# A change to a kernel

A Trainium2 kernel in raw Bass. Each change is traced through the code before it is run; then its result is given, and at the end why.

## The inputs

From the reference program:

~~~python
kernel_name = 'mk_gnn_resnorm_d4_gnn_r16_6ea98e'
~~~

The reference program's inputs, by name, type and shape:

~~~text
x: float32 [6250, 256]
src: int32 [100000]
dst: int32 [100000]
edge_weight: float32 [100000]
edge_weight1: float32 [100000, 1]
L0_gnn_W: float32 [512, 256]
L0_gnn_b: float32 [256]
L1_gnn_W1: float32 [256, 256]
L1_gnn_att_src1: float32 [4, 64]
L1_gnn_att_dst1: float32 [4, 64]
L1_gnn_b1: float32 [256]
L1_gnn_W2: float32 [256, 64]
L1_gnn_att_src2: float32 [1, 64]
L1_gnn_att_dst2: float32 [1, 64]
L1_gnn_b2: float32 [64]
L1_gnn_Wf: float32 [64, 256]
L1_gnn_bf: float32 [256]
L2_gnn_weight: float32 [256, 256]
L2_gnn_bias: float32 [256]
L3_gnn_W1: float32 [256, 256]
L3_gnn_b1: float32 [256]
L3_gnn_W2: float32 [256, 256]
L3_gnn_b2: float32 [256]
L3_gnn_W3: float32 [256, 256]
L3_gnn_b3: float32 [256]
L3_gnn_mw1: float32 [1, 8]
L3_gnn_mb1: float32 [8]
L3_gnn_mw2: float32 [8, 1]
L3_gnn_mb2: float32 [1]
~~~

## The kernel

This version passes the check below. Parts that the changes do not touch are left out, as marked.

~~~python
import itertools
import math
from collections import namedtuple
from contextlib import ExitStack, contextmanager
import numpy as np
import concourse.bass as bass
from concourse import mybir
P = 128
RING = 16
HALF = RING // 2
BUFS = 4
BATCH = 4
ONEHOTS = 8
AHEAD = 16
WITHIN = 2
COPIES = 4
# ... lines 17 to 34 left out
    blocks = 2 * math.ceil((nodes + P) / P / 2)
# ... lines 36 to 42 left out
    g.rows = math.ceil(g.nodes / P)
# ... lines 44 to 60 left out
def tiles_of(stack, nc):
    def sbuf(name, shape, dtype=FP32):
        return stack.enter_context(nc.sbuf_tensor(f"{name}_{nc.next_id()}", shape, dtype))
    def psum(name, shape=(P, 512), dtype=FP32):
        return stack.enter_context(nc.psum_tensor(f"{name}_{nc.next_id()}", list(shape), dtype))
    return sbuf, psum
def aggregate(nc, g, table, features, weights, heads, first_pass, softmax=False):
# ... lines 68 to 72 left out
    loops = g.tiles // RING
    with ExitStack() as stack:
        sbuf, psum = tiles_of(stack, nc)
        rows = sbuf("rows", [P, RING, table.shape[1]])
# ... lines 77 to 279 left out
def copy_sums(block, act, s, j, b, runs, zeros):
# ... lines 281 to 287 left out
    block.nc.scalar.copy(here, zeros).then_inc(s.cleared, 1)
class ScaledBlock:
    names = ("loaded", "own_loaded", "turned", "left_ready", "multiplied", "used", "finished", "stored")
# ... lines 291 to 294 left out
        self.own_rows, self.left = sbuf("own_rows", [P, g.features]), sbuf("left", [P, 2, P])
        self.biased, self.out = sbuf("biased", [P, g.features]), sbuf("out", [P, g.features])
        self.turned, self.product = psum("turned"), psum("product")
    def sync_start(self, sync, s):
        sync.dma_start(self.own_rows[:], self.own[0:P, :]).then_inc(s.own_loaded, 16)
        sync.dma_start(self.factor[:], by_rows(self.factor_dram)).then_inc(s.loaded, 16)
        sync.dma_start(self.bias[:], on_all(self.bias_dram)).then_inc(s.loaded, 16)
        sync.sem_inc(s.stored, 16)
    def sync(self, sync, s, j, b, following):
        if following is not None:
            sync.wait_ge(s.turned, j + 2)
            sync.dma_start(self.own_rows[:], self.own[nodes_of(following), :]).then_inc(s.own_loaded, 16)
# ... lines 307 to 313 stand in the diff
        pe.wait_ge(s.loaded, 32)
    def pe_first(self, pe, s, j, b, runs):
        matmul, identity = self.nc.tensor.matmul, self.g.identity[:]
        pe.wait_ge(s.own_loaded, j * 16 + 16)
        pe.wait_ge(s.added, runs)
        pe.wait_ge(s.left_ready, j + 1)
        for c in range(2):
            to = by_chunk(self.turned)[:, c, :]
            matmul(to, self.own_rows[:, c * P:(c + 1) * P], identity, start=c == 0, stop=False)
            done = matmul(to, identity, self.g.acc[:, c, nodes_of(b)], start=False, stop=c == 1)
        done.then_inc(s.turned, 1)
    def pe_second(self, pe, s, j, b):
# ... lines 326 to 334 left out
    def act_first(self, act, s, j, b, runs, zeros):
# ... lines 336 to 338 left out
        self.nc.scalar.copy(self.g.acc[:, :, nodes_of(b)], zeros).then_inc(s.cleared, 1)
    def act_second(self, act, s, j, b):
        act.wait_ge(s.used, j + 2)
        act.wait_ge(s.stored, j * 16 + 16)
# ... lines 343 to 356 left out
class WeightedBlock:
    names = ("loaded", "sums_ready", "multiplied", "used", "turned", "x_ready", "left_ready", "projected", "biased",
             "finished", "stored", "kept", *Normalised.names)
# ... lines 360 to 364 left out
        self.sums, self.left = sbuf("sums", [P, 2, P]), sbuf("left", [P, 2, P])
        self.biased_rows = sbuf("biased", [P, g.features])
        self.out = sbuf("out", [P, g.features])
        self.product, self.turned, self.projected = psum("product"), psum("turned"), psum("projected")
        self.normalised = Normalised(nc, g, sbuf)
    def sync_start(self, sync, s):
        for n, (tile, dram) in enumerate(zip((self.factor, self.bias, self.next_factor, self.next_bias), self.drams)):
            sync.dma_start(tile[:], on_all(dram) if n % 2 else by_rows(dram)).then_inc(s.loaded, 16)
        sync.sem_inc(s.stored, 16)
    def sync(self, sync, s, b, final=False):
        sync.wait_ge(s.x_ready, b + 2)
        sync.dma_start(self.keep[nodes_of(b), :], x_of(self.g, b)).then_inc(s.kept, 16)
# ... lines 377 to 384 stand in the diff
        pe.sem_inc(s.projected, 1)
        pe.wait_ge(s.loaded, 64)
    def pe_first(self, pe, s, b, runs):
        matmul, to = self.nc.tensor.matmul, self.product[:, 0:self.g.features]
        pe.wait_ge(s.used, b + 1)
        pe.wait_ge(s.sums_ready, b + 1)
        for c in range(2):
            matmul(to, self.sums[:, c, :], self.factor[:, c, :], start=c == 0, stop=False)
        matmul(to, self.g.identity[:], x_of(self.g, b), start=False, stop=True).then_inc(s.multiplied, 1)
    def pe_second(self, pe, s, b):
        pe.wait_ge(s.normal_ready, b + 1)
        pe.wait_ge(s.left_ready, b + 1)
# ... lines 397 to 412 left out
    def act_first(self, act, s, b, runs, zeros):
        copy_sums(self, act, s, b, b, runs, zeros)
        self.normalised.act(act, s, b)
    def act_second(self, act, s, b):
# ... lines 417 to 423 left out
        act.wait_ge(s.stored, b * 16 + 16)
# ... lines 425 to 446 left out
class LastBlock:
    names = ("own_loaded", "sums_ready", "multiplied", "used", "kept", *Normalised.names)
# ... lines 449 to 455 left out
    def sync_start(self, sync, s):
        sync.dma_start(self.own_rows[:], self.own[0:P, :]).then_inc(s.own_loaded, 16)
        sync.sem_inc(s.kept, 16)
    def sync(self, sync, s, j, b, following):
        if following is not None:
            sync.wait_ge(s.multiplied, j + 2)
            sync.dma_start(self.own_rows[:], self.own[nodes_of(following), :]).then_inc(s.own_loaded, 16)
        count = min(P, max(0, self.g.nodes - b * P))
        if count:
            sync.wait_ge(s.normal_ready, j + 1)
            sync.dma_start(self.output[nodes_of(b, count), :], self.normalised.normal[0:count, :]
                           ).then_inc(s.kept, 16)
    def sync_end(self, sync, s):
        sync.wait_ge(s.kept, 16 * (math.ceil(self.g.nodes / P) + 1))
# ... lines 470 to 484 left out
    def act_first(self, act, s, j, b, runs, zeros):
        copy_sums(self, act, s, j, b, runs, zeros)
# ... lines 487 to 491 left out
    def dve_first(self, dve, s, j, b):
        x = x_of(self.g, b)
        dve.wait_ge(s.kept, self.stores_before(j) * 16 + 16)
# ... lines 495 to 502 left out
def edge_pass(nc, g, table, weights, kind, **fields):
    loops, batches = g.tiles // RING, RING // BATCH
    with ExitStack() as stack:
        sbuf, psum = tiles_of(stack, nc)
        rows = sbuf("rows", [P, RING, g.features])
        onehots = sbuf("onehots", [P, AHEAD, P])
        index = sbuf("index", [P, RING], INT32)
        zeros = sbuf("zeros", [P, 2, P])
        banks = [psum(f"bank{h}") for h in range(2)]
        ends = kind(nc, g, sbuf, psum, **fields)
        gathered_names = [f"gathered{k}" for k in range(RING)]
        with phase(nc, "index_ready", "issued", "landed", "onehot_ready", "summed", "added", "cleared",
# ... lines 515 to 519 left out
                    for k in range(RING):
                        if k % HALF == 0:
                            pool.wait_ge(s.index_ready, i * 2 + (k // HALF + 1))
                        if k % BATCH == 0:
                            pool.wait_ge(s.summed, i * batches + (k // BATCH + 1))
                            pool.sem_inc(s.issued, 1)
                        nc.gpsimd.indirect_dma_start(
                            rows[:, k, :], None, table,
                            bass.IndirectOffsetOnAxis(ap=index[:, k:k + 1], axis=0),
                        ).then_inc(gathered[k], 16)
            @block.sync
            def _(sync):
# ... lines 532 to 539 stand in the diff
                def next_indices(i, half):
                    for k in range(half * HALF, (half + 1) * HALF):
                        act.wait_ge(gathered[k], i * 16 + 16)
                    act.sem_inc(s.landed, 1)
                    nc.scalar.copy(index[:, half * HALF:(half + 1) * HALF],
                                   g.source[:, bass.ds(i * RING + (RING + half * HALF), HALF)]
                                   ).then_inc(s.index_ready, 1)
                for half in range(2):
                    nc.scalar.copy(index[:, half * HALF:(half + 1) * HALF],
                                   g.source[:, half * HALF:(half + 1) * HALF]).then_inc(s.index_ready, 1)
                ends.act_start(act, s)
                act.wait_ge(s.cleared, 1)
                for i in range(WITHIN):
                    next_indices(i, 0)
                    next_indices(i, 1)
                with act.Fori(WITHIN, loops) as i:
                    ends.act_first(act, s, i - WITHIN, i * 2 + 2, zeros[:])
# ... lines 557 to 563 stand in the diff
            def _(pe):
                pe.sem_inc(s.summed, batches)
                def multiply(i, k):
                    h, first, final = k // HALF, k % HALF == 0, k % HALF == HALF - 1
                    if first:
                        pe.wait_ge(s.added, i * 2 + (h + 1))
                    pe.wait_ge(gathered[k], i * 16 + 16)
                    if k % BATCH == 0:
                        pe.wait_ge(s.onehot_ready, i * batches + (k // BATCH + 1))
                    for c in range(2):
                        done = nc.tensor.matmul(by_chunk(banks[h])[:, c, :], rows[:, k, c * P:(c + 1) * P],
                                                onehots[:, k, :], start=first and c == 0, stop=final and c == 1)
                    if k % BATCH == BATCH - 1:
                        done.then_inc(s.summed, 1)
                for i in range(WITHIN):
                    for k in range(RING):
                        multiply(i, k)
                ends.pe_start(pe, s)
                with pe.Fori(WITHIN, loops) as i:
                    for k in range(RING):
                        multiply(i, k)
                        if k == 3:
                            ends.pe_first(pe, s, i - WITHIN, i * 2 + 2)
                        if k == 9:
# ... lines 588 to 594 stand in the diff
            @block.vector
            def _(dve):
                def make(i, half):
                    for k in range(half * HALF, (half + 1) * HALF):
                        if k % BATCH == 0:
                            dve.wait_ge(s.summed, i * batches + (k // BATCH + 1))
                        tile = bass.ds(i * RING + k, 1)
                        made = nc.vector.tensor_scalar(onehots[:, k, :], g.iota[:], g.half_offset[:, tile],
                                                       weights[:, 0, tile], ALU.is_equal, ALU.mult)
                        if k % BATCH == BATCH - 1:
                            made.then_inc(s.onehot_ready, 1)
                def add(h, base, summed, before):
# ... lines 607 to 621 left out
                    if b is not None:
                        dve.wait_ge(s.cleared, b + 2)
                    add(0, base[1], i * batches + (batches + HALF // BATCH), i * 2 + 2)
                    if b is not None:
                        ends.dve_second(dve, s, b)
                nc.vector.memset(zeros[:], 0.0).then_inc(s.cleared, 1)
                nc.vector.memset(banks[1][:, 0:2 * P], 0.0).then_inc(s.added, 1)
                for i in range(WITHIN):
                    turn(i, bases(i))
                ends.dve_start(dve, s)
                with dve.Fori(WITHIN, loops) as i:
                    turn(i, bases(i), i - WITHIN)
# ... lines 634 to 645 stand in the diff
        free = lowest - 1
        gap = GROUP_TURNS // len(these)
        for at, b in enumerate(these):
            turns[n * GROUP_TURNS + 1 + at * gap].append(b)
    final = list(range(free, g.untouched - 1, -1))
    for at, b in enumerate(final):
        turns[g.turns - 1 - at].append(b)
    rest = list(range(g.turns - WITHIN, min(free + 1, g.untouched)))
    return turns, rest
def dense_pass(nc, g, table, weights, kind, **fields):
    loops, batches = g.turns, RING // BATCH
    steps_of_group = g.rows
# ... lines 658 to 680 left out
    with ExitStack() as stack:
        sbuf, psum = tiles_of(stack, nc)
        rows = sbuf("rows", [P, RING, g.features])
        onehots = sbuf("onehots", [P, AHEAD, P])
        index = sbuf("index", [P, RING], INT32)
        zeros = g.ahead[:].rearrange("p (c n) -> p c n", n=P)
# ... lines 687 to 691 left out
        ends = kind(nc, g, sbuf, psum, **fields)
        gathered_names = [f"gathered{k}" for k in range(RING)]
        with phase(nc, "index_ready", "issued", "landed", "onehot_ready", "summed", "added", "cleared",
# ... lines 695 to 739 left out
            def _(act):
# ... lines 741 to 747 left out
                def first(j, b, runs):
                    if group_of(b):
                        act.wait_ge(s.group_added, group_of(b))
                    ends.act_first(act, s, j, b, runs, zeros)
# ... lines 752 to 821 left out
            def _(dve):
# ... lines 823 to 850 left out
                nc.vector.memset(zeros, 0.0).then_inc(s.cleared, 1)
# ... lines 852 to 877 left out
class AttentionBlock:
# ... lines 879 to 954 left out
    def act_clear(self, act, s, b, zeros):
# ... lines 956 to 960 left out
        self.nc.scalar.copy(self.g.acc[0:self.lanes, 0:self.chunks, nodes_of(b)],
                            zeros[0:self.lanes, 0:self.chunks, :]).then_inc(s.cleared, 1)
# ... lines 963 to 1006 left out
                                     ).then_inc(s.divided, 1)
class FirstAttentionBlock(AttentionBlock):
    names = ("stored", *AttentionBlock.names)
    def __init__(self, nc, g, sbuf, psum, own, features, heads, feature_bias, factor, store):
        super().__init__(nc, g, sbuf, psum, own, features, heads, feature_bias, True)
        self.factor, self.store, self.columns = factor, store, store.shape[1]
        self.out = sbuf("out", [P, self.columns])
    def sync_begin(self, sync, s):
        self.sync_start(sync, s)
        sync.sem_inc(s.stored, 16)
    def sync_store(self, sync, s, b):
# ... lines 1018 to 1024 stand in the diff
        pe.wait_ge(s.used, b + 1)
        for c in range(self.chunks):
            done = self.nc.tensor.matmul(self.product[:, 0:self.columns], self.left[:, c, :],
                                         self.factor[:, c, 0:self.columns], start=c == 0,
                                         stop=c == self.chunks - 1)
        done.then_inc(s.multiplied, 1)
    def act_begin(self, act, s):
        self.act_start(act, s)
        act.sem_inc(s.used, 1)
        act.wait_ge(s.loaded, 16 * self.chunks)
    def act_late(self, act, s, b):
        act.wait_ge(s.multiplied, b + 2)
        act.wait_ge(s.stored, b * 16 + 16)
# ... lines 1038 to 1047 left out
class SecondAttentionBlock(AttentionBlock):
    names = ("kept", "x_ready", *AttentionBlock.names, *Normalised.names)
    def __init__(self, nc, g, sbuf, psum, own, features, heads, feature_bias, factor, bias, store):
        super().__init__(nc, g, sbuf, psum, own, features, heads, feature_bias, False)
        self.factor_dram, self.bias_dram, self.store = factor, bias, store
        self.factor, self.bias = sbuf("factor", [features, g.features]), sbuf("bias", [P, g.features])
        self.normalised = Normalised(nc, g, sbuf)
    def sync_begin(self, sync, s):
        self.sync_start(sync, s)
        sync.dma_start(self.factor[:], self.factor_dram).then_inc(s.loaded, 16)
        sync.dma_start(self.bias[:], on_all(self.bias_dram)).then_inc(s.loaded, 16)
        sync.sem_inc(s.kept, 16)
    def sync_store(self, sync, s, b):
# ... lines 1061 to 1067 stand in the diff
    def pe_third(self, pe, s, b):
        to = self.product[:, 0:self.g.features]
        pe.wait_ge(s.left_ready, b + 2)
        pe.wait_ge(s.used, b + 1)
        self.nc.tensor.matmul(to, self.left[:, 0, :], self.factor[:], start=True, stop=False)
        self.nc.tensor.matmul(to, self.g.identity[:], x_of(self.g, b), start=False, stop=True
                              ).then_inc(s.multiplied, 1)
    def act_begin(self, act, s):
        self.act_start(act, s)
        act.sem_inc(s.x_ready, 1)
        act.wait_ge(s.loaded, 48)
    def act_late(self, act, s, b):
# ... lines 1080 to 1088 left out
    def dve_late(self, dve, s, b):
        dve.wait_ge(s.x_ready, b + 1)
        dve.wait_ge(s.kept, b * 16 + 16)
# ... lines 1092 to 1100 left out
def attention_pass(nc, g, table, kind, inside, **fields):
    loops, batches, per_half = g.tiles // RING, RING // BATCH, HALF // BATCH
    with ExitStack() as stack:
        sbuf, psum = tiles_of(stack, nc)
        ends = kind(nc, g, sbuf, psum, own=table, **fields)
        features, heads, chunks, width = ends.features, ends.heads, ends.chunks, ends.width
        share, lanes, folded = features // heads, ends.lanes, ends.folded
        rows = sbuf("rows", [P, RING, table.shape[1]])
# ... lines 1109 to 1113 left out
        zeros = sbuf("zeros", [P, 2, P])
# ... lines 1115 to 1127 left out
        with phase(nc, "index_ready", "issued", "landed", "onehot_ready", "summed", "added", "cleared", "scaled",
# ... lines 1129 to 1147 left out
            def _(sync):
# ... lines 1149 to 1162 left out
                for n in range(2):
                    load_half(0, n)
                ends.sync_begin(sync, s)
                for n in range(2, 4):
                    load_half(0, n)
                for i in range(WITHIN + 1):
                    if i == WITHIN:
                        ends.sync_own(sync, s, 0)
                    load_half(i, 4)
                    load_half(i, 5)
                with sync.Fori(WITHIN + 1, loops - 1) as i:
                    ends.sync_own(sync, s, i - WITHIN)
# ... lines 1175 to 1185 stand in the diff
                def exponentials(i, batch):
                    act.wait_ge(s.exponent_ready, i * batches + (batch + 1))
                    nc.scalar.activation(weight_bank[:, batch, :, :], exponent[:, batch, :, :], ACT.Exp
                                         ).then_inc(s.weight_ready, 1)
                    kept = (rows[:, batch * BATCH:(batch + 1) * BATCH, features:features + 1] if folded
                            else edge_weight[:, batch, :, :])
                    nc.scalar.activation(kept, exponent[:, batch, :, :], ACT.Exp).then_inc(s.weight_kept, 1)
                    if batch % 2 == 1:
                        at = batch // 2 * HALF
                        nc.scalar.copy(index[:, at:at + HALF], g.source[:, bass.ds(i * RING + (RING + at), HALF)]
                                       ).then_inc(s.index_ready, 1)
                def turn(i, b=None, late=None):
# ... lines 1198 to 1204 left out
                    if b is not None:
                        ends.act_clear(act, s, b, zeros)
                    if late is not None:
                        ends.act_late(act, s, late)
                    exponentials(i, 3)
                    if late is not None:
                        ends.act_later(act, s, late)
                for half in range(2):
                    nc.scalar.copy(index[:, half * HALF:(half + 1) * HALF],
                                   g.source[:, half * HALF:(half + 1) * HALF]).then_inc(s.index_ready, 1)
                for i in range(WITHIN):
                    turn(i)
                ends.act_begin(act, s)
                act.wait_ge(s.cleared, 1)
# ... lines 1219 to 1231 stand in the diff
                pe.sem_inc(s.summed, batches)
                def shares(i, n):
                    if not inside:
                        return
                    h = n % 2
                    pe.wait_ge(s.from_window_ready, i * 2 + (n + 1))
                    pe.wait_ge(share_loaded[h], i * 16 + 16 * (n // 2 + 1))
                    if not (isinstance(i, int) and 2 * i + n < 2):
                        pe.wait_ge(s.exponent_ready, i * batches + (n - 1) * per_half)
                    for k in range(HALF):
                        done = nc.tensor.matmul(share_banks[h][:, k, :], from_window[:, h, k, :],
                                                window_share[:, h, :], start=True, stop=True)
# ... lines 1244 to 1264 left out
                        if k % HALF == BATCH - 1:
                            shares(i, k // HALF + 1)
                        if late is not None and k == 2:
                            ends.pe_third(pe, s, late)
                        if b is not None and k == 7:
                            ends.pe_first(pe, s, b, i * 2 + 2)
                        if b is not None and k == 13:
                            ends.pe_second(pe, s, b)
                shares(0, 0)
                for i in range(WITHIN):
                    turn(i)
                ends.pe_start(pe, s)
# ... lines 1277 to 1285 stand in the diff
            def _(dve):
                def exponents(i, batch):
                    slots = slice(batch * BATCH, (batch + 1) * BATCH)
                    for k in range(slots.start, slots.stop):
                        dve.wait_ge(gathered[k], i * 16 + 16)
                    if inside:
                        dve.wait_ge(s.shared, i * 2 + (batch // per_half + 1))
                        at = batch % per_half * BATCH
                        d = share_banks[batch // per_half][:, at:at + BATCH, :]
                    else:
                        d = g.alpha[:, 0:heads, bass.ds(i * RING + batch * BATCH, BATCH)].rearrange("p h i -> p i h")
                    to, rest = exponent[:, batch, :, :], bound[:]
# ... lines 1298 to 1358 left out
                nc.vector.memset(zeros[:], 0.0).then_inc(s.cleared, 1)
                for n in range(2):
                    turned_onehots(0, n)
                if not folded and inside:
                    nc.vector.memset(g.z, 0.0)
                nc.vector.memset(banks[1][:, 0:(chunks + 1) * P], 0.0).then_inc(s.added, 1)
                ends.dve_prepare(dve, s)
                for i in range(WITHIN):
                    turn(i)
                turn(WITHIN, 0)
                with dve.Fori(WITHIN + 1, loops) as i:
                    turn(i, i - WITHIN, i - (WITHIN + 1))
# ... lines 1371 to 1381 stand in the diff
        sbuf, psum = tiles_of(stack, nc)
        x_window = sbuf("x_window", [P, 2, g.features])
        source_row = sbuf("source_row", [P, 2, HALF, P], INT32)
        values = sbuf("values", [P, 2, HALF, 3])
        onehots = sbuf("onehots", [P, BUFS, P])
        same_source = sbuf("same_source", [P, BUFS, P])
        scrap = sbuf("scrap", [P, HALF, P])
        repeats = sbuf("repeats", [P, 2, HALF])
        moved = sbuf("moved", [P, 2, HALF])
        index = sbuf("index", [P, 2, HALF], INT32)
        cross = sbuf("cross", [P, BUFS, P])
        rows = sbuf("rows", [P, HALF, g.features])
# ... lines 1394 to 1404 left out
        with phase(nc, "kept", "x_loaded0", "x_loaded1", "row_loaded0", "row_loaded1", "own", "index_ready",
# ... lines 1406 to 1410 left out
            def _(pool):
                if first_pass:
                    pool.wait_ge(g.support_zeroed, 16 * 2 * HALF)
                for slot in range(HALF):
                    for part in range(2):
                        pool.dma_start(spare[slot, part], zeros[:, 0:P]).then_inc(scattered[slot], 16)
# ... lines 1417 to 1431 left out
                        ).then_inc(scattered[k % HALF], 16)
                for slot in range(HALF):
                    pool.wait_ge(scattered[slot], 16 * (g.tiles // HALF + 2))
                pool.wait_ge(s.index_ready, g.tiles // HALF + 1)
            @block.sync
            def _(sync):
                later, fifth = [], g.blocks // 5
                if first_pass:
                    x_rows = g.x_dram.rearrange("(b p) f -> p b f", p=P)
                    later += [(g.x[:, b:b + fifth, :], x_rows[:, b:b + fifth, :]) for b in range(0, g.blocks, fifth)]
                    for n, dram in scratch.items():
                        target = dram.rearrange("(p i) v -> p (i v)", p=P)
# ... lines 1444 to 1449 stand in the diff
                    if not first_pass:
                        return
                    sync.wait_ge(s.tail_used, i + 1)
                    sync.dma_start(tail_row[:], g.key_row[0:1, bass.ds(i * (TAIL_BATCH * P), width)]
                                   .to_broadcast([P, width])).then_inc(s.tail_loaded, 16)
                matrix_steps = g.matrix.rearrange("(i q p n) a -> p i q (n a)", i=g.tiles // RING, p=P, n=GROUP)
                def zero(i, q):
                    if first_pass:
                        sync.dma_start(matrix_steps[:, bass.ds(i, 1), q, :].rearrange("p i n -> p (i n)"),
                                       zeros[:, 0:GROUP]).then_inc(g.matrix_zeroed, 16)
                def loads(i):
                    tail(i)
# ... lines 1462 to 1473 left out
                for i, (out, in_) in enumerate(later):
                    loads(i)
                    sync.dma_start(out, in_).then_inc(s.kept, 16)
                with sync.Fori(len(later), g.tiles // RING) as i:
                    loads(i)
                if later:
                    sync.wait_ge(s.kept, 16 * len(later))
# ... lines 1481 to 1642 left out
def write_matrix(nc, g, pool, first, count):
    for n in range(first, first + count):
        at = g.turns * RING - g.tail + n
        nc.gpsimd.indirect_dma_start(
            g.matrix, bass.IndirectOffsetOnAxis(ap=g.matrix_index[:, at:at + 1], axis=0),
            g.matrix_value[:, at:at + 1], None,
            bounds_check=g.matrix.shape[0] - 1, oob_is_err=False).then_inc(g.matrix_written, 16)
# ... lines 1650 to 1697 left out
def set_up(nc, g, t, support, zeros):
    with ExitStack() as stack:
# ... lines 1700 to 1719 left out
        tail_dst, later = sbuf("tail_dst", [P, tail_tiles]), sbuf("later", [P, tail_tiles])
# ... lines 1721 to 1726 left out
        hid = t.L3_gnn_mw2.shape[0]
        with phase(nc, "loaded", "iota", "own", "relu", "added", "gated", "kept",
                   "turned", "wide", "zeros_ready", "keyed", "keys_kept") as (block, s):
            @block.sync
            def _(sync):
                for out, dram in ((g.source[:, 0:g.tiles], t.src_tile),
# ... lines 1733 to 1738 left out
                    sync.dma_start(out, dram).then_inc(s.loaded, 16)
                for at, param in ((0, t.L3_gnn_mw1), (hid, t.L3_gnn_mb1), (2 * hid, t.L3_gnn_mw2),
                                  (3 * hid, t.L3_gnn_mb2)):
                    n = hid if at < 3 * hid else 1
                    sync.dma_start(mlp[:, at:at + n], param.rearrange("a b -> (a b)").unsqueeze(0).to_broadcast([P, n])
                                   if len(param.shape) == 2 else param.unsqueeze(0).to_broadcast([P, n])
                                   ).then_inc(s.loaded, 16)
                sync.wait_ge(s.keyed, 1)
                lead = no_key.shape[1]
# ... lines 1748 to 1754 left out
                sync.dma_start(row[g.key_row.shape[1] - P:].unsqueeze(0), no_key[:, 0:P]).then_inc(s.keys_kept, 16)
# ... lines 1756 to 1761 left out
            def _(act):
                act.wait_ge(s.loaded, 16 * 12)
                act.wait_ge(s.zeros_ready, 1)
                for n in range(COPIES):
                    flat = support[n].rearrange("n f -> (n f)")
                    size = flat.shape[0] // parts
                    for part in range(parts):
                        target = flat[part * size:(part + 1) * size].rearrange("(p z) -> p z", p=P)
                        act.dma_start(target, zeros).then_inc(g.support_zeroed, 16)
# ... lines 1771 to 1782 left out
            def _(pe):
                pe.wait_ge(s.kept, 1)
# ... lines 1785 to 1790 left out
            def _(dve):
                link = linker(dve, s.own)
                nc.vector.memset(zeros, 0.0).then_inc(s.zeros_ready, 1)
# ... lines 1794 to 1831 left out
                for n in range(1, GROUPS):
                    link(nc.vector.tensor_scalar(later[:], tail_dst[:], g.nodes - n * GROUP - 0.5,
                                                 float((g.rows * P + 1) * GROUP), ALU.is_lt, ALU.mult))
                    link(nc.vector.tensor_tensor(entry, entry, later[:], ALU.add))
                link(nc.vector.tensor_scalar(later[:], tail_dst[:], g.nodes - 0.5, SKIPPED, ALU.is_gt, ALU.mult))
# ... lines 1837 to 1845 left out
                nc.vector.scalar_tensor_tensor(entry, later[:], outside[:, 0:1], entry, ALU.add, ALU.add)
# ... lines 1847 to 1853 left out
                nc.vector.tensor_reduce(small[:, 2:3], g.reset[:], AXX, ALU.min).then_inc(s.kept, 1)
# ... lines 1855 to 1886 left out
        after, totals = psum("after")[:, 0:g.blocks], psum("totals")[:, 0:g.blocks]
# ... lines 1888 to 1936 left out
        ends = sbuf("ends", [P, columns])
# ... lines 1938 to 1967 left out
        rows = sbuf("rows", [P, RING, heads])
# ... lines 1969 to 1997 left out
def store_edges(nc, g, pairs):
    with phase(nc, "stored") as (block, s):
        @block.sync
        def _(sync):
            for dram, tile in pairs:
                sync.dma_start(dram, tile, allow_slow_non_contiguous=True).then_inc(s.stored, 16)
            sync.wait_ge(s.stored, 16 * len(pairs))
# ... lines 2005 to 2220 left out
def lay_out_weights(nc, g, exponents, inverse, spare, heads, planes):
    rows = max(r for r in range(1, P + 1) if g.tiles % r == 0)
# ... lines 2223 to 2225 left out
    with ExitStack() as stack:
# ... lines 2227 to 2229 left out
        with phase(nc, "product", "stored", "loaded", "turned", "copied") as (block, s):
            jobs = [(h, n) for h in range(heads) for n in range(groups)]
            @block.sync
            def _(sync):
                sync.wait_ge(s.product, 1)
                for h in range(heads):
                    sync.dma_start(planes[h].rearrange("(p i) -> p i", p=P), product[:, h, :]).then_inc(s.stored, 16)
                sync.wait_ge(s.stored, 16 * heads)
# ... lines 2238 to 2264 left out
def combine(nc, g, spec):
# ... lines 2266 to 2279 left out
    with ExitStack() as stack:
# ... lines 2281 to 2305 left out
        with phase(nc, "issued", "product_used", "added", "loaded0", "loaded1", "scaled", "copied", "turned", "summed", "left_ready",
                   "pairs_added", "selector_zeroed", "selector_ready", "own_added", "support_summed", "support_turned", "multiplied", "finished", "out_free",
                   "stored0", "stored1") as (block, s):
            loaded, stored = [s.loaded0, s.loaded1], [s.stored0, s.stored1]
# ... lines 2310 to 2326 left out
            if not residual:
                @block.gpsimd
                def _(pool):
                    pool.sem_inc(s.out_free, body)
                    with pool.Fori(0, g.blocks // body) as i:
                        for h in range(2):
# ... lines 2333 to 2336 left out
                            ).then_inc(stored[h], 16)
                        for h in range(2):
                            pool.wait_ge(stored[h], i * 16 + 16)
# ... lines 2340 to 2463 left out
            def _(dve):
# ... lines 2465 to 2503 left out
                def use_product(i, j):
# ... lines 2505 to 2510 left out
                    if spec.finish in ("relu", "add"):
                        first = nc.vector.tensor_tensor(to, got, spec.bias[:], ALU.add)
                    elif spec.finish == "weight_sum":
                        first = nc.vector.scalar_tensor_tensor(to, spec.bias[:], g.weight_sum[:, blk(i, j)],
                                                               got, ALU.mult, ALU.add)
                    elif spec.finish == "last":
                        first = nc.vector.tensor_tensor(to, got, rows[:, j, :], ALU.add)
                    elif spec.finish == "scale":
                        first = nc.vector.scalar_tensor_tensor(to, got, g.root_degree[:, blk(i, j)],
# ... lines 2520 to 2560 left out
def project(nc, g, spec):
# ... lines 2562 to 2572 left out
    with ExitStack() as stack:
# ... lines 2574 to 2584 left out
        with phase(nc, "own", "variance_ready", "root_ready", "normed", "kept", "turned", "left_ready",
                   "multiplied", "biased", "finished", "out_free", "stored0", "stored1") as (block, s):
            stored = [s.stored0, s.stored1]
# ... lines 2588 to 2592 left out
            def _(sync):
                if not product_of:
                    for n, (dram, tile, b) in enumerate(spec.norm_stores):
                        sync.wait_ge(s.normed, b)
                        sync.dma_start(dram, tile).then_inc(stored[0], 16)
                    sync.wait_ge(stored[0], 16 * len(spec.norm_stores))
                    return
                sync.sem_inc(s.out_free, body)
                with sync.Fori(0, g.blocks // body) as i:
                    for h in range(2):
                        sync.wait_ge(s.finished, i * body + ((h + 1) * group + depth))
                        sync.dma_start(
                            spec.store[nodes(i, h * group, group), :].rearrange("(b p) f -> p b f", p=P),
                            out[:, h * group:(h + 1) * group, 0:spec.stored_columns]).then_inc(stored[h], 16)
                    for h in range(2):
                        sync.wait_ge(stored[h], i * 16 + 16)
                        sync.sem_inc(s.out_free, group)
            @block.scalar
            def _(act):
# ... lines 2612 to 2616 left out
                act.sem_inc(s.kept, depth)
                def keep(i, j):
                    act.wait_ge(s.normed, i * body + (j + 1))
                    nc.scalar.copy(g.x[:, blk(i, j), :].rearrange("p a f -> p (a f)"), normal[:, j % depth, :]
                                   ).then_inc(s.kept, 1)
# ... lines 2622 to 2659 left out
            def _(dve):
# ... lines 2661 to 2674 left out
                def normalise(i, j):
                    x = g.x[:, blk(i, j), :].rearrange("p a f -> p (a f)")
                    if product_of:
                        dve.wait_ge(s.kept, i * body + (j + 1))
# ... lines 2679 to 2704 left out
def load(nc, *pairs):
    with phase(nc, "loaded") as (block, s):
        @block.sync
        def _(sync):
            for tile, dram in pairs:
                sync.dma_start(tile, dram, allow_slow_non_contiguous=True).then_inc(s.loaded, 16)
            sync.wait_ge(s.loaded, 16 * len(pairs))
def by_rows(weight):
    return weight.rearrange("(c p) n -> p c n", p=min(P, weight.shape[0]))
def on_all(bias):
    return bias.unsqueeze(0).to_broadcast([P, bias.shape[0]])
def load_weights(nc, pairs, factors):
    with ExitStack() as stack:
        sbuf, _ = tiles_of(stack, nc)
        widest = max(weight.shape[1] for _, weight, _, _ in factors)
        att = sbuf("att", [P, len(factors), 2, widest])
        each = sbuf("each", [P, 2, 2, widest])
        with phase(nc, "own", "loaded") as (block, s):
            @block.sync
            def _(sync):
                for f, (factor, weight, att_src, att_dst) in enumerate(factors):
                    n = weight.shape[1]
# ... lines 2727 to 2730 left out
                for tile, dram in pairs:
                    sync.dma_start(tile, dram).then_inc(s.loaded, 16)
                sync.wait_ge(s.loaded, 16 * (3 * len(factors) + len(pairs)))
            @block.vector
            def _(dve):
                link = linker(dve, s.own)
                dve.wait_ge(s.loaded, 16 * (3 * len(factors) + len(pairs)))
                for f, (factor, weight, att_src, att_dst) in enumerate(factors):
                    heads, n = att_src.shape[0], weight.shape[1]
# ... lines 2740 to 2750 left out
def build_program(nc, t, output):
    nodes, features, edges = t.nodes, t.x.shape[1], t.edges
    tiles, blocks = sizes(nodes, edges)
    g = Graph()
    g.nodes, g.edges, g.features, g.tiles, g.blocks = nodes, edges, features, tiles, blocks
    dense_sizes(g)
    padded, slots = blocks * P, tiles * P
    heads, hidden = t.L1_gnn_att_src1.shape
    def dram(name, shape):
        return nc.dram_tensor(name, shape, FP32, kind="Internal").ap()
    g.half_offset_dram = dram("half_offset_dram", [P, tiles])
    g.half_base_float_dram = dram("half_base_float_dram", [1, tiles // HALF])
    g.source_flat, g.dst_flat, g.x_dram = t.src_flat, t.dst_flat, t.x
    g.key_row = dram("key_row", [1, (tiles - g.tail + 2) * P])
    support = [dram(f"support{n}", [padded + P, features]) for n in range(COPIES)]
    spare = dram("spare", [HALF, 2, P, P])
    rows1, rows2 = dram("gat_rows1", [padded, features + 2 * heads]), dram("gat_rows2", [padded, hidden + 2])
# ... lines 2768 to 2773 stand in the diff
    g.matrix = dram("matrix", [GROUPS * g.rows * P * GROUP, 1])
    with ExitStack() as stack:
        sbuf, _ = tiles_of(stack, nc)
        g.source = sbuf("source", [P, tiles + RING], INT32)
        g.source_chunk = sbuf("source_chunk", [P, tiles + RING], INT32)
        g.edge_values = sbuf("edge_values", [P, tiles, 3])
        g.half_base = sbuf("half_base", [1, tiles // HALF + 3], INT32)
        g.window_lane = sbuf("window_lane", [P, tiles // HALF + 2])
        g.half_base_float = sbuf("half_base_float", [1, tiles // HALF])
        g.half_last_window = sbuf("half_last_window", [1, 1], INT32)
        g.half_offset = sbuf("half_offset", [P, tiles])
# ... lines 2785 to 2833 left out
        with inner:
            top, bottom = part("top", [P, 2, features]), part("bottom", [P, 2, features])
            bias = part("bias", [P, features])
            with ExitStack() as first:
                zeros = tiles_of(first, nc)[0]("zeros", [P, (blocks + 1) * features * COPIES // (2 * HALF)])
                set_up(nc, g, t, support, zeros[:])
# ... lines 2840 to 2844 left out
                windows(nc, g, lambda first: scatter_by_source(nc, g, support, spare, scratch, zeros[:], histogram,
# ... lines 2846 to 2873 left out
        with ExitStack():
            factor = factor2
            def first_again():
                inner, part = scoped()
                with inner:
                    bias = part("bias", [P, 2])
                    load(nc, *((bias[:, c:c + 1], t.L1_gnn_b1[c * P:(c + 1) * P].unsqueeze(1)) for c in range(2)))
                    combine(nc, g, spec(own=rows1, heads=heads, factor=[factor], feature_bias=bias, rectify=True,
                                        columns=hidden + 2, store=rows2, stored_columns=hidden + 2, logits_at=hidden,
                                        finish="logits"))
            attend(nc, g, rows1, logits1, features, heads, segment[heads], scratch, planes, FirstAttentionBlock,
                   False, clear_sums, first_again, lambda: None, feature_bias=t.L1_gnn_b1, factor=factor, store=rows2)
        load(nc, (g.x[0:heads], by_block(norm1)[0:heads]))
        g.z = g.acc[0:1, 1, :]
        norm_store = [(by_block(norm2)[:, b:min(b + 10, blocks), :],
                       g.x[:, b:min(b + 10, blocks), :], min(b + 10, blocks)) for b in range(0, blocks, 10)]
        def second_again():
            inner, part = scoped()
            with inner:
# ... lines 2893 to 2896 left out
                combine(nc, g, spec(own=rows2, features=hidden, heads=1, factor=[factor], feature_bias=feature_bias,
                                    bias=bias, finish="add"))
            project(nc, g, spec(finish="norm", norm_stores=norm_store))
        attend(nc, g, rows2, logits2, hidden, 1, segment[1], scratch, planes, SecondAttentionBlock, True,
               None, second_again,
               lambda: load(nc, (g.x[:], by_block(norm1))), feature_bias=t.L1_gnn_b2, factor=t.L1_gnn_Wf,
               bias=t.L1_gnn_bf, store=norm2)
# ... lines 2904 to 2908 left out
        def weighted_again():
            inner, part = scoped()
            with inner:
# ... lines 2912 to 2915 left out
                project(nc, g, spec(factor=factor, bias=bias, store=gcn[0], finish="scale"))
            store_edges(nc, g, [(by_block(norm3), g.x[:])])
        def scaled_again(n, weight, bias_dram):
            inner, part = scoped()
            with inner:
                factor, bias = part("factor", [P, 2, features]), part("bias", [P, features])
                load(nc, (factor[:], by_rows(weight)), (bias[:], on_all(bias_dram)))
                combine(nc, g, spec(own=gcn[n], factor=[factor], bias=bias, rectify=True, store=gcn[n + 1],
                                    finish="scale"))
        def last_again():
            combine(nc, g, spec(own=gcn[2], finish="last"))
            project(nc, g, spec(finish="norm", norm_stores=out_stores))
        edge_pass(nc, g, norm2, edge_weight, WeightedBlock, factor=t.L2_gnn_weight, bias=t.L2_gnn_bias,
                  keep=norm3, next_factor=t.L3_gnn_W1, next_bias=t.L3_gnn_b1, store=gcn[0])
        again_if_uneven(nc, g, norm2, edge_weight, lambda: load(nc, (g.x[:], by_block(norm2))), weighted_again)
        for n, (w, b) in enumerate(((t.L3_gnn_W2, t.L3_gnn_b2), (t.L3_gnn_W3, t.L3_gnn_b3))):
            dense_pass(nc, g, gcn[n], gate, ScaledBlock, own=gcn[n], factor=w, bias=b, store=gcn[n + 1])
            again_if_uneven(nc, g, gcn[n], gate, lambda: None, lambda n=n, w=w, b=b: scaled_again(n, w, b))
        dense_pass(nc, g, gcn[2], gate, LastBlock, own=gcn[2], output=output)
        again_if_uneven(nc, g, gcn[2], gate, lambda: load(nc, (g.x[:], by_block(norm3))), last_again)
# ... lines 2936 to 2939 left out
def lay_out(inputs):
    nodes, edges = inputs["x"].shape[0], inputs["src"].shape[0]
    tiles, blocks = sizes(nodes, edges)
    g = Graph()
    g.nodes, g.edges, g.tiles, g.blocks = nodes, edges, tiles, blocks
# ... lines 2945 to 2953 left out
    before = np.concatenate([np.full(1, -1, dst.dtype), dst[:-1]])
    arrays = {n: np.ascontiguousarray(inputs[n]) for n in _PLAIN}
    x = np.zeros((blocks * P, inputs["x"].shape[1]), np.float32)
# ... lines 2957 to 2963 left out
def kernel(**inputs):
# ... lines 2965 to 2968 left out
    t = {n: nc.dram_tensor(f"in_{n}", a.shape, mybir.dt.from_np(a.dtype), kind="ExternalInput").ap()
         for n, a in arrays.items()}
    t.update(nodes=inputs["x"].shape[0], edges=inputs["src"].shape[0])
    output = nc.dram_tensor("out", inputs["x"].shape, FP32, kind="ExternalOutput").ap()
# ... lines 2973 to 2975 left out
~~~

## The check

Each version is built for the chip and then run in the instruction-level simulator with its race detector on. The run must end, and the outputs must be finite and agree with the reference within bounds. A version can fail by a data race, a semaphore race, a deadlock, NaN or inf, wrong values, a read of memory that it has not written, or a refusal by the build. The simulator fills memory that was never written with NaN and refuses most reads of bytes that still belong to an earlier tile.

## Change 1, to the kernel above

~~~diff
--- before.py
+++ after.py
@@ -307,7 +307,7 @@
         sync.wait_ge(s.finished, j + 2)
         sync.dma_start(self.store[nodes_of(b), :], self.out[:]).then_inc(s.stored, 16)
     def sync_end(self, sync, s):
-        sync.wait_ge(s.stored, 16 * (self.g.blocks + 1))
+        sync.wait_ge(s.stored, 16 * (self.g.rows + 1))
     def pe_start(self, pe, s):
         pe.sem_inc(s.turned, 1)
         pe.sem_inc(s.multiplied, 1)
@@ -377,8 +377,8 @@
         sync.wait_ge(s.finished, b + 2)
         sync.dma_start(self.store[nodes_of(b), :], self.out[:]).then_inc(s.stored, 16)
     def sync_end(self, sync, s):
-        sync.wait_ge(s.stored, 16 * (self.g.blocks + 1))
-        sync.wait_ge(s.kept, 16 * self.g.blocks)
+        sync.wait_ge(s.stored, 16 * (self.g.rows + 1))
+        sync.wait_ge(s.kept, 16 * self.g.rows)
     def pe_start(self, pe, s):
         pe.sem_inc(s.multiplied, 1)
         pe.sem_inc(s.turned, 1)
@@ -532,8 +532,8 @@
                 ends.sync_start(sync, s)
                 with sync.Fori(0, loops - WITHIN) as b:
                     ends.sync(sync, s, b)
-                for b in range(loops - WITHIN, g.blocks):
-                    ends.sync(sync, s, b, b == g.blocks - 1)
+                for b in range(loops - WITHIN, g.rows):
+                    ends.sync(sync, s, b, b == g.rows - 1)
                 ends.sync_end(sync, s)
             @block.scalar
             def _(act):
@@ -557,7 +557,7 @@
                     next_indices(i, 0)
                     next_indices(i, 1)
                     ends.act_second(act, s, i - WITHIN)
-                for b in range(loops - WITHIN, g.blocks):
+                for b in range(loops - WITHIN, g.rows):
                     ends.act_first(act, s, b, 2 * loops + 2, zeros[:])
                     ends.act_second(act, s, b)
             @block.tensor
@@ -588,7 +588,7 @@
                             ends.pe_second(pe, s, i - WITHIN)
                         if k == 13:
                             ends.pe_third(pe, s, i - WITHIN)
-                for b in range(loops - WITHIN, g.blocks):
+                for b in range(loops - WITHIN, g.rows):
                     ends.pe_first(pe, s, b, 2 * loops + 2)
                     ends.pe_second(pe, s, b)
                     ends.pe_third(pe, s, b)
@@ -634,12 +634,12 @@
                 final = dve.value_load(g.half_base[0:1, g.tiles // HALF:g.tiles // HALF + 1], min_val=0,
                                        max_val=(g.blocks - 1) * P)
                 add(1, final, g.tiles // BATCH + batches, 2 * loops + 1)
-                for b in range(loops - WITHIN, g.blocks):
+                for b in range(loops - WITHIN, g.rows):
                     ends.dve_first(dve, s, b)
                     ends.dve_second(dve, s, b)
 def ends_by_turn(g):
     turns = {t: [t - WITHIN] for t in range(WITHIN, g.turns)}
-    free, taken = g.blocks - 1, []
+    free, taken = g.rows - 1, []
     for n in range(1, GROUPS):
         lowest = math.ceil((g.nodes - n * GROUP) / P)
         these = list(range(free, lowest - 1, -1))
@@ -1018,7 +1018,7 @@
         sync.wait_ge(s.used, b + 2)
         sync.dma_start(self.store[nodes_of(b), :], self.out[:]).then_inc(s.stored, 16)
     def sync_end(self, sync, s):
-        sync.wait_ge(s.stored, 16 * (self.g.blocks + 1))
+        sync.wait_ge(s.stored, 16 * (self.g.rows + 1))
         sync.wait_ge(s.loaded, 16 * self.chunks)
     def pe_third(self, pe, s, b):
         pe.wait_ge(s.left_ready, b + 2)
@@ -1061,7 +1061,7 @@
         sync.wait_ge(s.normal_ready, b + 1)
         sync.dma_start(self.store[nodes_of(b), :], self.normalised.normal[:]).then_inc(s.kept, 16)
     def sync_end(self, sync, s):
-        sync.wait_ge(s.kept, 16 * (self.g.blocks + 1))
+        sync.wait_ge(s.kept, 16 * (self.g.rows + 1))
     def pe_start(self, pe, s):
         super().pe_start(pe, s)
         pe.wait_ge(s.loaded, 48)
@@ -1175,11 +1175,11 @@
                     load_half(i, 4)
                     load_half(i, 5)
                     ends.sync_store(sync, s, i - (WITHIN + 1))
-                for b in range(loops - 1 - WITHIN, g.blocks):
-                    if b < g.blocks - 1:
+                for b in range(loops - 1 - WITHIN, g.rows):
+                    if b < g.rows - 1:
                         ends.sync_own(sync, s, b)
                     ends.sync_store(sync, s, b - 1)
-                ends.sync_store(sync, s, g.blocks - 1)
+                ends.sync_store(sync, s, g.rows - 1)
                 ends.sync_end(sync, s)
             @block.scalar
             def _(act):
@@ -1219,13 +1219,13 @@
                 turn(WITHIN, 0)
                 with act.Fori(WITHIN + 1, loops) as i:
                     turn(i, i - WITHIN, i - (WITHIN + 1))
-                for b in range(loops - WITHIN, g.blocks + 1):
-                    if b < g.blocks:
+                for b in range(loops - WITHIN, g.rows + 1):
+                    if b < g.rows:
                         ends.act_own(act, s, b)
                     ends.act_left(act, s, b - 1)
                     ends.act_late(act, s, b - 1)
                     ends.act_later(act, s, b - 1)
-                    if b < g.blocks:
+                    if b < g.rows:
                         ends.act_clear(act, s, b, zeros)
             @block.tensor
             def _(pe):
@@ -1277,9 +1277,9 @@
                 turn(WITHIN, 0)
                 with pe.Fori(WITHIN + 1, loops) as i:
                     turn(i, i - WITHIN, i - (WITHIN + 1))
-                for b in range(loops - WITHIN, g.blocks + 1):
+                for b in range(loops - WITHIN, g.rows + 1):
                     ends.pe_third(pe, s, b - 1)
-                    if b < g.blocks:
+                    if b < g.rows:
                         ends.pe_first(pe, s, b, 2 * loops + 2)
                         ends.pe_second(pe, s, b)
             @block.vector
@@ -1371,11 +1371,11 @@
                 final = dve.value_load(g.half_base[0:1, g.tiles // HALF:g.tiles // HALF + 1], min_val=0,
                                        max_val=(g.blocks - 1) * P)
                 add(1, final, g.tiles // BATCH + batches, 2 * loops + 1)
-                for b in range(loops - WITHIN, g.blocks + 1):
+                for b in range(loops - WITHIN, g.rows + 1):
                     ends.dve_divide(dve, s, b - 1)
                     ends.dve_late(dve, s, b - 1)
                     ends.dve_later(dve, s, b - 1)
-                    if b < g.blocks:
+                    if b < g.rows:
                         ends.dve_invert(dve, s, b)
 def scatter_by_source(nc, g, support, spare, scratch, zeros, histogram, first_pass):
     with ExitStack() as stack:
@@ -1444,6 +1444,7 @@
                         for at in range(0, g.tiles * n, zeros.shape[1]):
                             to = min(at + zeros.shape[1], g.tiles * n)
                             later.append((target[:, at:to], zeros[:, 0:to - at]))
+                    later += [(dram[g.rows * P:, :], zeros[:, 0:dram.shape[1]]) for dram in g.unfinished]
                     later += [(g.half_offset_dram[:], g.half_offset[:]),
                               (g.half_base_float_dram[:], g.half_base_float[:])]
                 def tail(i):
@@ -2768,6 +2769,7 @@
     logits1, logits2 = dram("gat_logits1", [padded, heads]), dram("gat_logits2", [padded, 1])
     norm1, norm2, norm3 = (dram(f"norm{n}", [padded, features]) for n in (1, 2, 3))
     gcn = [dram(f"gcn_rows{n}", [padded, features]) for n in range(3)]
+    g.unfinished = rows2, logits2, norm2, norm3, *gcn
     scratch = {n: dram(f"scratch{n}", [slots, n]) for n in (2 * heads, heads, 2, 1)}
     segment = {n: dram(f"segment{n}", [slots, n]) for n in (heads, 1)}
     planes = dram("planes", [heads, slots])
~~~

### Trace

1. The hunks in order.
- ScaledBlock `sync_end`: the `s.stored` total goes from blocks+1 to rows+1.
- WeightedBlock `sync_end`: the `s.stored` and `s.kept` totals.
- `edge_pass`: the tail loops of sync, act, pe and dve now end at `g.rows`, and the `final` argument moves with them.
- `ends_by_turn`: `free` starts at `g.rows - 1`.
- First and Second AttentionBlock `sync_end`: the `s.stored` and `s.kept` totals.
- `attention_pass`: the tails of sync, act, pe and dve.
- `scatter_by_source`: seven more entries in `later`. Each is a DMA from `zeros` to the rows from `g.rows * P` on of a DRAM tensor, counted on `s.kept`.
- `build_program`: `g.unfinished = rows2, logits2, norm2, norm3, *gcn`.

2. Sizes. `blocks = 2 * math.ceil((nodes + P) / P / 2)` and `g.rows = math.ceil(g.nodes / P)`. So blocks is rows+1 when rows is odd and rows+2 when rows is even. With 10000 nodes as a sample, rows = 79 and blocks = 80. Every real node lies below rows*P, so the dropped blocks hold no output row.

3. ScaledBlock store count. `sync_start` adds 16 to `s.stored`, and each end adds 16. With rows ends the total is 16*(rows+1), which equals the new wait. In WeightedBlock, `kept` has no initial increment and each `sync` adds 16, giving 16*rows. Both are full totals, so the waits still mean that every store has landed.

4. `edge_pass` tails. Sample: loops = 79, so the Fori covers b = 0..76 and the tails cover 77 and 78 on all four engines. Sync waits `s.finished, b + 2`, which is 80 at b = 78. Act, pe and dve each run first, second and third for b = 78, and no engine runs b = 79. Does `final` change anything? The printed body of WeightedBlock.sync never uses it. The four ranges share both bounds, so no wait is left without its producer.

5. `attention_pass` tails, sample loops = 79. The sync Fori runs i = 3..77, so `sync_own(b)` runs for 1..75 after `sync_own(0)`. The tail b = 76..78 owns 76 and 77 and stores 75, 76 and 77, and then the last call stores 78. The highest own load fetches block 78, the last one that is used. Act, pe and dve run b = 77..79: the late parts handle b-1 = 76..78, and `act_own`, `pe_first`, `dve_invert` and `act_clear` handle 77 and 78. Stores for b = 0..78 give 79 increments plus the initial one, 16*80, and `sync_end` waits 16*(79+1). SecondAttentionBlock counts `kept` the same way. This closes.

6. `ends_by_turn`. Regular turns handle 0..turns-3. `rest` runs from turns-2 up to `min(free + 1, g.untouched)`, `final` holds untouched..free, and the group lists hold free+1..rows-1. Is every block 0..rows-1 handled once? The partition has the same form with the top lowered, so the number of ends is rows, matching step 3. Can `len(these)` be zero and break `gap`? For n = 1 it is rows - ceil((nodes-GROUP)/P), which is at least 1 for a GROUP of at least P; GROUP's value is left out. The lists for later groups do not depend on the starting value.

7. LastBlock. Its `sync_end` already waits `math.ceil(self.g.nodes / P) + 1`, and `count` was zero for the dropped blocks, so those never stored. Now every end stores. `dve.wait_ge(s.kept, self.stores_before(j) * 16 + 16)` uses `stores_before`, whose body is left out. Nothing printed shows it tied to blocks, so no fault follows from it. The dense engine loops are also left out.

8. Who reads the rows that are no longer written? The recovery paths do: `load(nc, (g.x[:], by_block(norm2)))`, the same for norm3, and `combine` with own=rows2 or own=gcn[n]. In the sample they include rows 10112..10239. A logits window that starts at a real node may also span past rows*P. All seven tensors are in `g.unfinished`. norm1 and rows1 are not stored by the changed block ends: the printed `store=` arguments are rows2, norm2, gcn[0] and gcn[n+1], and `keep` is norm3. The list covers every changed destination, plus logits2.

9. The zero DMAs. Destination `dram[g.rows * P:, :]` is [(blocks-rows)*P, columns] and the source is `zeros[:, 0:columns]`, [128, columns]. With blocks = rows+1 both are [128, columns]. With rows even the destination would have 256 rows and the shapes would disagree; the node count decides this. The width of `zeros` is (blocks+1)*features*COPIES//16: with features 256 in the sample, 81*256*4/16 = 5184 elements, enough for 256 or hidden+2 columns. `logits2` is one contiguous 4-byte element per row, so its last dim has step 1. It is slow but carries no stride. DMA between SBUF and DRAM on the sync queue is legal.

10. Ordering of the zero DMAs. Each increments `s.kept` by 16, and `sync.wait_ge(s.kept, 16 * len(later))` waits for the full total. The Trainium skill, on why a DMA increments by 16, warns that a partial value proves nothing when DMAs share a semaphore; here the wait is for all of it. `zeros` is memset in `set_up` and only read in the printed lines of this phase. The destinations are first stored in later phases. No race is visible.

11. Trip count. `later` grows by seven, and `sync.Fori(len(later), g.tiles // RING)` starts later. Sample: five x parts, about five scratch parts and two half tensors make 12, now 19, below about 79 turns. `loads(i)` still runs once per i, so its counts are unchanged. The list is built before `enumerate(later)`, so the length is consistent.

12. The accumulator. Block 79 of `g.acc` is no longer cleared after a pass. `add` may place a window there, since its base may be as high as (blocks-1)*P. Does the residue reach a real node? Adds are per column, and in these passes only ends for the same block read those columns; ends stop at rows-1. For real edges the one-hot columns past the last node are zero, and padding contributions are finite. The residue stays in unused columns. `g.x` block 79 keeps older finite values and is read only for padded nodes.

13. Weighing. All printed counts agree, and the skipped blocks contain only padding. The riskiest new access is the read of the unwritten last block of norm2, norm3, rows2 and gcn; it is closed by the `g.unfinished` entries and the full `s.kept` wait. The remaining risks are the shape match for an even row count and the unprinted `stores_before` and dense loops. The forecast is a pass.

Verdict before the run: it passes the check (chance of passing: 83 in 100).

### Result

The version passed the check. It also gave the right result on a Trainium2 chip.

## Why change 1 passed

A near version produced NaN or inf:

~~~text
NonfiniteError: gat_rows2 has 62 nan elements, 48.4375%
~~~

From that version to this one:

~~~diff
--- before.py
+++ after.py
@@ -1445,4 +1445,5 @@
                             to = min(at + zeros.shape[1], g.tiles * n)
                             later.append((target[:, at:to], zeros[:, 0:to - at]))
+                    later += [(dram[g.rows * P:, :], zeros[:, 0:dram.shape[1]]) for dram in g.unfinished]
                     later += [(g.half_offset_dram[:], g.half_offset[:]),
                               (g.half_base_float_dram[:], g.half_base_float[:])]
@@ -2769,4 +2770,5 @@
     norm1, norm2, norm3 = (dram(f"norm{n}", [padded, features]) for n in (1, 2, 3))
     gcn = [dram(f"gcn_rows{n}", [padded, features]) for n in range(3)]
+    g.unfinished = rows2, logits2, norm2, norm3, *gcn
     scratch = {n: dram(f"scratch{n}", [slots, n]) for n in (2 * heads, heads, 2, 1)}
     segment = {n: dram(f"segment{n}", [slots, n]) for n in (heads, 1)}
~~~

The change stops the block ends at `g.rows`, so rows from `g.rows * P` to `padded` of the tensors they fill are no longer stored. Later code still reads tables of `padded` rows, and the check fills unwritten memory with NaN.

Two additions keep this right: `g.unfinished = rows2, logits2, norm2, norm3, *gcn`, and the `later` entry that copies `zeros` into `dram[g.rows * P:, :]`. The copies run in the first `scatter_by_source`, and `sync.wait_ge(s.kept, 16 * len(later))` waits for the full total. The full increment meaning landed data is the Trainium skill's DMA rule; the need to write before reading is the check's rule.

The near version lacks exactly these two lines and stops with `gat_rows2 has 62 nan elements, 48.4375%`. 62 / 0.484375 is 128, so 128 elements were checked and 66 were finite. A read lying wholly inside the unwritten tail would have been all NaN, so this one mixed stored and unstored rows. The message does not name the instruction; likely it is a 128-row window or gather that crosses the end of the stored rows, in code left out. `gat_rows2` is `rows2`, first in the added list. The near message shows only this tensor.

The trace in hindsight. The forecast was right. Step 8 decided it: it asked who reads the rows no longer written, named a logits window that "may also span past rows*P", and matched every changed destination to `g.unfinished`. Step 10 closed the ordering with the full `s.kept` wait. One detail of step 4 is false: it says that act, pe and dve each run first, second and third for b = 78, but the printed `edge_pass` tails call a third part on pe alone (`ends.pe_third`), while act and dve run only first and second. The four ranges still share both bounds, so its conclusion stands. 

Step 9's doubt about an even row count is settled for this input: the zero copies built and ran, which a 256-row destination against a 128-partition source would not be expected to do. Step 7's doubt on `stores_before` and the dense loops is settled by the pass for this input too. Steps 5 (what `sync_own` fetches), 6 (`GROUP`), 11 (the scratch count) and 12 (finite padding contributions) leaned on left-out lines or sample values.

To carry over. When a change shortens the loops that store padded blocks, list every DRAM tensor those loops filled and check that its tail rows are written elsewhere, and waited for, before any window, gather or whole-table read can reach them.
